# Per-tile residual loads and output stores, earlier weight splitting and a deeper gather ring in the shared-expert phase

A Trainium2 kernel in raw Bass, reviewed for correctness before it was run.

## The reference

~~~python
import numpy as np
import jax
import jax.numpy as jnp
def _softmax(x, axis=-1):
    return jax.nn.softmax(x, axis=axis)
def _gelu(x):
    return jax.nn.gelu(x, approximate=True)
def _silu(x):
    return jax.nn.silu(x)
def _sigmoid(x):
    return jax.nn.sigmoid(x)
def _layernorm(x, axis=-1, eps=1e-05):
    m = jnp.mean(x, axis=axis, keepdims=True)
    v = jnp.var(x, axis=axis, keepdims=True)
    return (x - m) / jnp.sqrt(v + eps)
def _scatter_add(tgt, idx, src, axis=0):
    return tgt.at[idx].add(src)
def _segment_sum(src, seg, n):
    return jax.ops.segment_sum(src, seg, n)
kernel_name = 'mk_recurrent_d2_jaxref_r8_6437e5'
def setup_inputs(seed: int=0):
    np.random.seed(seed)
    _w = jnp.asarray
    def _L0_attn_setup():
        import math
        import jax, jax.numpy as jnp
        import numpy as np
        HID = 256
        H = 16
        HKV = 8
        D = HID // H
        F = D
        SEQ = 256
        BATCH = 2
        THETA = 10000.0
        def _rotate_half(x):
            x1, x2 = (x[..., :x.shape[-1] // 2], x[..., x.shape[-1] // 2:])
            return jnp.concatenate((-x2, x1), axis=-1)
        def _softmax_kernel(x, R):
            n = jnp.sqrt(jnp.sum(x * x, axis=-1, keepdims=True))
            x = x / jnp.maximum(n, 1e-06)
            p = jnp.einsum('...d,ed->...e', x, R)
            feats = jnp.concatenate([jnp.sin(p), jnp.cos(p)], axis=-1)
            return feats / math.sqrt(F)
        key = jax.random.key(seed)
        ks = jax.random.split(key, 10)
        s = lambda k, shape, scale=0.02: jax.random.normal(k, shape, dtype=jnp.float32) * scale
        return {'hidden_states': jax.random.normal(ks[0], (BATCH, SEQ, HID), dtype=jnp.float32), 'Wq': s(ks[1], (HID, HID)), 'bq': s(ks[2], (HID,)), 'Wk': s(ks[3], (HKV * D, HID)), 'bk': s(ks[4], (HKV * D,)), 'Wv': s(ks[5], (HKV * D, HID)), 'bv': s(ks[6], (HKV * D,)), 'Wo': s(ks[7], (HID, HID)), 'bo': s(ks[8], (HID,)), 'rand_matrix': jax.random.normal(ks[9], (F // 2, D), dtype=jnp.float32)}
    _L0_attn_in = _L0_attn_setup()
    def _L0_ffn_setup():
        import jax, jax.numpy as jnp
        import numpy as np
        from functools import partial
        SEQ, BATCH, HIDDEN = (256, 4, 256)
        FFN = 176
        N_EXPERTS = 8
        TOP_K = 2
        EPS = 1e-20
        key = jax.random.key(seed)
        k0, k1, k2, k3 = jax.random.split(key, 4)
        x = jax.random.normal(k0, (SEQ, BATCH, HIDDEN), dtype=jnp.float32)
        wg = jax.random.normal(k1, (N_EXPERTS, HIDDEN), dtype=jnp.float32) * 0.02
        w1 = jax.random.normal(k2, (N_EXPERTS, HIDDEN, 2 * FFN), dtype=jnp.float32) * 0.02
        w2 = jax.random.normal(k3, (N_EXPERTS, FFN, HIDDEN), dtype=jnp.float32) * 0.02
        return {'x': x, 'wg': wg, 'w1': w1, 'w2': w2}
    _L0_ffn_in = _L0_ffn_setup()
    def _L1_attn_setup():
        import jax, jax.numpy as jnp
        import numpy as np
        N_HEADS = 16
        key = jax.random.key(seed)
        ks = jax.random.split(key, 9)
        B, S, D = (2, 256, 256)
        s = 0.02
        return {'X': jax.random.normal(ks[0], (B, S, D), jnp.float32), 'Wq': jax.random.normal(ks[1], (D, D), jnp.float32) * s, 'bq': jax.random.normal(ks[2], (D,), jnp.float32) * s, 'Wk': jax.random.normal(ks[3], (D, D), jnp.float32) * s, 'bk': jax.random.normal(ks[4], (D,), jnp.float32) * s, 'Wv': jax.random.normal(ks[5], (D, D), jnp.float32) * s, 'bv': jax.random.normal(ks[6], (D,), jnp.float32) * s, 'Wo': jax.random.normal(ks[7], (D, D), jnp.float32) * s, 'bo': jax.random.normal(ks[8], (D,), jnp.float32) * s}
    _L1_attn_in = _L1_attn_setup()
    def _L1_ffn_setup():
        import jax, jax.numpy as jnp
        import numpy as np
        B, S, H = (4, 128, 256)
        E, K, I, SI = (16, 4, 176, 704)
        def _silu_mul(gu, inter):
            return jax.nn.silu(gu[:, :inter]) * gu[:, inter:]
        key = jax.random.key(seed)
        ks = jax.random.split(key, 7)
        s = 0.02
        return {'hidden_states': jax.random.normal(ks[0], (B, S, H), jnp.float32), 'gate_w': jax.random.normal(ks[1], (E, H), jnp.float32) * s, 'expert_gate_up': jax.random.normal(ks[2], (E, 2 * I, H), jnp.float32) * s, 'expert_down': jax.random.normal(ks[3], (E, H, I), jnp.float32) * s, 'shared_gate_up': jax.random.normal(ks[4], (2 * SI, H), jnp.float32) * s, 'shared_down': jax.random.normal(ks[5], (H, SI), jnp.float32) * s, 'shared_gate_vec': jax.random.normal(ks[6], (1, H), jnp.float32) * s}
    _L1_ffn_in = _L1_ffn_setup()
    _d = {'L0_attn_hidden_states': _L0_attn_in['hidden_states'], 'L0_attn_Wq': _L0_attn_in['Wq'], 'L0_attn_bq': _L0_attn_in['bq'], 'L0_attn_Wk': _L0_attn_in['Wk'], 'L0_attn_bk': _L0_attn_in['bk'], 'L0_attn_Wv': _L0_attn_in['Wv'], 'L0_attn_bv': _L0_attn_in['bv'], 'L0_attn_Wo': _L0_attn_in['Wo'], 'L0_attn_bo': _L0_attn_in['bo'], 'L0_attn_rand_matrix': _L0_attn_in['rand_matrix'], 'L0_ffn_wg': _L0_ffn_in['wg'], 'L0_ffn_w1': _L0_ffn_in['w1'], 'L0_ffn_w2': _L0_ffn_in['w2'], 'L1_attn_Wq': _L1_attn_in['Wq'], 'L1_attn_bq': _L1_attn_in['bq'], 'L1_attn_Wk': _L1_attn_in['Wk'], 'L1_attn_bk': _L1_attn_in['bk'], 'L1_attn_Wv': _L1_attn_in['Wv'], 'L1_attn_bv': _L1_attn_in['bv'], 'L1_attn_Wo': _L1_attn_in['Wo'], 'L1_attn_bo': _L1_attn_in['bo'], 'L1_ffn_gate_w': _L1_ffn_in['gate_w'], 'L1_ffn_expert_gate_up': _L1_ffn_in['expert_gate_up'], 'L1_ffn_expert_down': _L1_ffn_in['expert_down'], 'L1_ffn_shared_gate_up': _L1_ffn_in['shared_gate_up'], 'L1_ffn_shared_down': _L1_ffn_in['shared_down'], 'L1_ffn_shared_gate_vec': _L1_ffn_in['shared_gate_vec']}
    _x0 = _d['L0_attn_hidden_states']
    _d['L0_attn_hidden_states'] = jax.random.normal(jax.random.fold_in(jax.random.key(seed), 1), (4, 1024, 256), dtype=_x0.dtype)
    del _x0
    return _d
def reference(L0_attn_hidden_states, L0_attn_Wq, L0_attn_bq, L0_attn_Wk, L0_attn_bk, L0_attn_Wv, L0_attn_bv, L0_attn_Wo, L0_attn_bo, L0_attn_rand_matrix, L0_ffn_wg, L0_ffn_w1, L0_ffn_w2, L1_attn_Wq, L1_attn_bq, L1_attn_Wk, L1_attn_bk, L1_attn_Wv, L1_attn_bv, L1_attn_Wo, L1_attn_bo, L1_ffn_gate_w, L1_ffn_expert_gate_up, L1_ffn_expert_down, L1_ffn_shared_gate_up, L1_ffn_shared_down, L1_ffn_shared_gate_vec):
    def _L0_attn_ref(hidden_states, Wq, bq, Wk, bk, Wv, bv, Wo, bo, rand_matrix):
        import math
        import jax, jax.numpy as jnp
        import numpy as np
        HID = 256
        H = 16
        HKV = 8
        D = HID // H
        F = D
        SEQ = 256
        BATCH = 2
        THETA = 10000.0
        def _rotate_half(x):
            x1, x2 = (x[..., :x.shape[-1] // 2], x[..., x.shape[-1] // 2:])
            return jnp.concatenate((-x2, x1), axis=-1)
        def _softmax_kernel(x, R):
            n = jnp.sqrt(jnp.sum(x * x, axis=-1, keepdims=True))
            x = x / jnp.maximum(n, 1e-06)
            p = jnp.einsum('...d,ed->...e', x, R)
            feats = jnp.concatenate([jnp.sin(p), jnp.cos(p)], axis=-1)
            return feats / math.sqrt(F)
        b, s, _ = hidden_states.shape
        q = (hidden_states @ Wq.T + bq).reshape(b, s, H, D).transpose(0, 2, 1, 3)
        k = (hidden_states @ Wk.T + bk).reshape(b, s, HKV, D).transpose(0, 2, 1, 3)
        v = (hidden_states @ Wv.T + bv).reshape(b, s, HKV, D).transpose(0, 2, 1, 3)
        inv_freq = 1.0 / THETA ** (jnp.arange(0, D, 2, dtype=jnp.float32) / D)
        freqs = jnp.arange(s, dtype=jnp.float32)[:, None] * inv_freq[None, :]
        emb = jnp.concatenate((freqs, freqs), axis=-1)
        cos = jnp.cos(emb)[None, None, :, :]
        sin = jnp.sin(emb)[None, None, :, :]
        q = q * cos + _rotate_half(q) * sin
        k = k * cos + _rotate_half(k) * sin
        rep = H // HKV
        k = jnp.repeat(k, rep, axis=1)
        v = jnp.repeat(v, rep, axis=1)
        qp = _softmax_kernel(q, rand_matrix)
        kp = _softmax_kernel(k, rand_matrix)
        kv = jnp.einsum('bhsf,bhsd->bsfd', kp, v)
        out = jnp.einsum('bhsf,bsfd->bhsd', qp, kv)
        out = out.reshape(b, s, HID)
        return out @ Wo.T + bo
    def _L0_ffn_ref(x, wg, w1, w2):
        import jax, jax.numpy as jnp
        import numpy as np
        from functools import partial
        SEQ, BATCH, HIDDEN = (256, 4, 256)
        FFN = 176
        N_EXPERTS = 8
        TOP_K = 2
        EPS = 1e-20
        S, B, H = x.shape
        T = B * S
        xt = jnp.transpose(x, (1, 0, 2)).reshape(T, H)
        logits = xt @ wg.T
        scores = jax.nn.softmax(logits, axis=-1)
        topk_w, topk_i = jax.lax.top_k(scores, TOP_K)
        topk_w = topk_w / (jnp.sum(topk_w, axis=-1, keepdims=True) + EPS)
        C = jnp.zeros((T, N_EXPERTS), dtype=xt.dtype)
        C = C.at[jnp.arange(T)[:, None], topk_i].add(topk_w)
        def step(acc, inputs):
            w1e, w2e, ce = inputs
            h = xt @ w1e
            a, b = jnp.split(h, 2, axis=-1)
            y = jax.nn.silu(a) * b @ w2e
            return (acc + ce[:, None] * y, None)
        out0 = jnp.zeros((T, H), dtype=xt.dtype)
        out, _ = jax.lax.scan(step, out0, (w1, w2, C.T))
        return jnp.transpose(out.reshape(B, S, H), (1, 0, 2))
    def _L1_attn_ref(X, Wq, bq, Wk, bk, Wv, bv, Wo, bo):
        import jax, jax.numpy as jnp
        import numpy as np
        N_HEADS = 16
        B, S, D = X.shape
        H = N_HEADS
        d_head = D // H
        scale = jnp.asarray(1.0 / np.sqrt(np.sqrt(d_head)), X.dtype)
        Q = (X @ Wq.T + bq).reshape(B, S, H, d_head) * scale
        K = (X @ Wk.T + bk).reshape(B, S, H, d_head) * scale
        V = (X @ Wv.T + bv).reshape(B, S, H, d_head)
        scores = jnp.einsum('bqhd,bkhd->bhqk', Q, K)
        causal = jnp.tril(jnp.ones((S, S), bool))
        scores = jnp.where(causal[None, None], scores, -jnp.inf)
        attn = jax.nn.softmax(scores.astype(jnp.float32), axis=-1).astype(X.dtype)
        out = jnp.einsum('bhqk,bkhd->bqhd', attn, V).reshape(B, S, D)
        return out @ Wo.T + bo
    def _L1_ffn_ref(hidden_states, gate_w, expert_gate_up, expert_down, shared_gate_up, shared_down, shared_gate_vec):
        import jax, jax.numpy as jnp
        import numpy as np
        B, S, H = (4, 128, 256)
        E, K, I, SI = (16, 4, 176, 704)
        def _silu_mul(gu, inter):
            return jax.nn.silu(gu[:, :inter]) * gu[:, inter:]
        orig_shape = hidden_states.shape
        x = hidden_states.reshape(-1, H)
        router_logits = x @ gate_w.T
        routing_probs = jax.nn.softmax(router_logits.astype(jnp.float32), axis=-1)
        topk_w, topk_idx = jax.lax.top_k(routing_probs, K)
        topk_w = topk_w / topk_w.sum(axis=-1, keepdims=True)
        topk_w = topk_w.astype(x.dtype)
        combine = (jax.nn.one_hot(topk_idx, E, dtype=x.dtype) * topk_w[..., None]).sum(1)
        shared = _silu_mul(x @ shared_gate_up.T, SI) @ shared_down.T
        shared = shared * jax.nn.sigmoid(x @ shared_gate_vec.T)
        def step(acc, ew):
            w_gu, w_d, cw = ew
            h = _silu_mul(x @ w_gu.T, I)
            return (acc + h @ w_d.T * cw[:, None], None)
        acc0 = jnp.zeros_like(x)
        sparse, _ = jax.lax.scan(step, acc0, (expert_gate_up, expert_down, combine.T))
        return (shared + sparse).reshape(orig_shape)
    x = L0_attn_hidden_states
    xn = _layernorm(x, axis=-1)
    s = _L0_attn_ref(xn, L0_attn_Wq, L0_attn_bq, L0_attn_Wk, L0_attn_bk, L0_attn_Wv, L0_attn_bv, L0_attn_Wo, L0_attn_bo, L0_attn_rand_matrix)
    g = _silu(_L0_ffn_ref(xn, L0_ffn_wg, L0_ffn_w1, L0_ffn_w2))
    x = x + s * g
    xn = _layernorm(x, axis=-1)
    s = _L1_attn_ref(xn, L1_attn_Wq, L1_attn_bq, L1_attn_Wk, L1_attn_bk, L1_attn_Wv, L1_attn_bv, L1_attn_Wo, L1_attn_bo)
    g = _silu(_L1_ffn_ref(xn, L1_ffn_gate_w, L1_ffn_expert_gate_up, L1_ffn_expert_down, L1_ffn_shared_gate_up, L1_ffn_shared_down, L1_ffn_shared_gate_vec))
    x = x + s * g
    return x
_drawn_inputs = setup_inputs
def setup_inputs(seed=0):
    import zlib
    import numpy as np
    out = dict(_drawn_inputs(seed))
    spreads = {}
    factors = {'L0_attn_Wq': 8.0,
     'L0_attn_bq': 8.0,
     'L0_attn_Wk': 8.0,
     'L0_attn_bk': 8.0,
     'L0_attn_Wv': 8.0,
     'L0_attn_bv': 8.0,
     'L0_attn_Wo': 8.0,
     'L0_attn_bo': 8.0,
     'L0_attn_rand_matrix': 8.0,
     'L0_ffn_wg': 8.0,
     'L0_ffn_w1': 8.0,
     'L0_ffn_w2': 8.0,
     'L1_attn_Wq': 8.0,
     'L1_attn_bq': 8.0,
     'L1_attn_Wk': 8.0,
     'L1_attn_Wv': 8.0,
     'L1_attn_bv': 8.0,
     'L1_attn_Wo': 8.0,
     'L1_attn_bo': 8.0,
     'L1_ffn_gate_w': 8.0,
     'L1_ffn_expert_gate_up': 8.0,
     'L1_ffn_expert_down': 8.0,
     'L1_ffn_shared_gate_up': 8.0,
     'L1_ffn_shared_down': 8.0,
     'L1_ffn_shared_gate_vec': 8.0}
    for name, (base, spread) in spreads.items():
        noise = np.random.default_rng([zlib.crc32(name.encode()), seed]).standard_normal(out[name].shape)
        drawn = base * np.exp(spread * noise) if base else spread * noise
        out[name] = jnp.asarray(drawn.astype(out[name].dtype))
    for name, factor in factors.items():
        out[name] = (out[name] * factor).astype(out[name].dtype)
    return out
~~~

## The kernel before

This version passed the check below.

Parts that the change does not touch are left out, as marked.

~~~python
from contextlib import ExitStack, contextmanager
import concourse.bass as bass
from concourse import mybir
F32 = mybir.dt.float32
F32R = mybir.dt.float32r
BF16 = mybir.dt.bfloat16
ALU = mybir.AluOpType
ACT = mybir.ActivationFunctionType
AX = mybir.AxisListType
P = 128
BATCH, SEQ, HID = 4, 1024, 256
TOKENS = BATCH * SEQ
TILES = TOKENS // P
KT = HID // P
CHUNK = 512
CHUNKS = TOKENS // CHUNK
TPC = CHUNK // P
HEADS, D = 16, 16
KV_HEADS = 8
QK_HEADS = HEADS + KV_HEADS
SHARE = -2.0 * (HEADS // KV_HEADS) / D
RF = D // 2
POS_TILES = SEQ // P
EPS = 1e-5
NEG = -1e30
ROUND = 1.5 * 2.0 ** 23
TWO_PI = 6.283185005187988
MID = 176
# ... lines 29 to 31 left out
SHARED = 704
MIDS = -(-SHARED // P)
HALF = MID // 2
WU = 2 * MID
WE = KT * WU + 2 * HID
WT = 2 * KT * P + HID
W0 = HID + 2 * KV_HEADS * D + E0
SLOTS0, SLOTS1 = TOKENS * TOP0 // P + E0 - 1, TOKENS * TOP1 // P + E1 - 1
EMPTY = [-(-s // TILES) for s in (SLOTS0, SLOTS1)]
GH = 4
GROUPS = HEADS // GH
STRIP = 32
QK_TILES = 2 * HID // P
STACK = 4 * D
ROWS = STACK + 2
ROUNDS = GROUPS * BATCH
PADDED = 96
SPAN = SEQ // CHUNK
# ... lines 50 to 58 left out
def new_semaphore(nc, ctx, name):
    handle = ctx.enter_context(nc.semaphore(name))
# ... lines 61 to 77 left out
def tile_statistics(nc, ctx, tag, x_sb, mean_rstd):
    stats = ctx.enter_context(nc.sbuf_tensor(f"{tag}_stats", [P, 2, 6], F32))
    stats_step, aggr_step = new_semaphore(nc, ctx, f"{tag}_stats_step"), new_semaphore(nc, ctx, f"{tag}_aggr_step")
# ... lines 81 to 85 left out
def standardise(nc, tag, mean_rstd, statistics, load=None, shared=None):
    LOADS = TILES // 4
    with phase(nc, shared) as (ctx, block):
        def sem(name):
            return new_semaphore(nc, ctx, f"{tag}_{name}")
# ... lines 91 to 114 left out
def split_weights(nc, tag, pairs, loads, scale=(), shared=None):
    with phase(nc, shared) as (ctx, block):
        w_in = new_semaphore(nc, ctx, f"{tag}_w_in")
        hi_done = new_semaphore(nc, ctx, f"{tag}_hi_done")
        lo_done = new_semaphore(nc, ctx, f"{tag}_lo_done")
        scaled = new_semaphore(nc, ctx, f"{tag}_scaled")
        @block.sync
        def _(sp):
            for dst, src in loads:
                sp.dma_start(dst, src).then_inc(w_in, 16)
        @block.vector
        def _(dve):
            dve.wait_ge(w_in, 16 * len(loads))
            for dst, src, factor in scale:
                dve.tensor_scalar(dst, src, factor, None, ALU.mult).then_inc(scaled, 1)
            if scale:
                dve.wait_ge(scaled, len(scale))
            for raw, hi, lo in pairs:
                dve.tensor_copy(hi, raw).then_inc(hi_done, 1)
            for n, (raw, hi, lo) in enumerate(pairs):
                dve.wait_ge(hi_done, n + 1)
                dve.tensor_tensor(lo, raw, hi.bitcast(F32), ALU.subtract).then_inc(lo_done, 1)
            if pairs:
                dve.wait_ge(lo_done, len(pairs))
# ... lines 139 to 160 left out
def first_attention(nc, x_sb, rows, mean_rstd, xs_dram, logits, w_all, bias, cos, sin, rblk, ident, o_dram, shared=None):
    NQ, NQK = HEADS * D, QK_HEADS * D
    NE = E0
    with phase(nc, shared) as (ctx, block):
        def sem(name):
            return new_semaphore(nc, ctx, f"fa_{name}")
        def sb(name, shape, dt=F32):
            return ctx.enter_context(nc.sbuf_tensor(f"fa_{name}", shape, dt))
        def ps(name, shape, n):
            return [ctx.enter_context(nc.psum_tensor(f"fa_{name}{i}", shape, F32)) for i in range(n)]
        BATCHED = 4
# ... lines 172 to 182 left out
        A = sb("A", [P, 2, HEADS, KV_HEADS])
# ... lines 184 to 195 left out
        def _(sp):
# ... lines 197 to 200 left out
            def empty(t, i, b):
                for xs, wide in zip(xs_dram, EMPTY):
                    sp.dma_start(xs.rearrange("(p t) n -> p t n", p=P)[:, bass.ds(t * wide, wide), :].rearrange("p t n -> p (t n)"),
                                 blank[:, 0:wide * HID]).then_inc(emptied, 16)
            def store(t, i, b):
                seq = sp.snap(b) if not isinstance(b, int) else b
                sp.wait_ge(out_done, t + 1)
                sp.dma_start(o_dram[bass.ds(seq, 1), :, i * P:(i + 1) * P, :].rearrange("b h s d -> s (b h) d"),
                             out[:, i % 2, :].rearrange("p (h d) -> p h d", d=D)).then_inc(stored[i % 2], 16)
            in_steps(sp, (0, empty), (1, keep), (13, store), first=16)
            sp.wait_ge(emptied, 32 * TILES)
            for i in range(2):
                sp.wait_ge(kept[i], 8 * TILES)
                sp.wait_ge(stored[i], 8 * TILES)
        @block.vector
        def _(dve):
# ... lines 217 to 287 left out
        def _(act):
# ... lines 289 to 332 left out
            def take_out(t, i, b):
                act.wait_ge(sums_done, t + 1)
                if late(t, 2):
                    act.wait_ge(stored[i % 2], (t - i % 2) * 8)
                act.activation(out[:, i % 2, :], psO[:, 0:NQ], ACT.Copy).then_inc(out_done, 1)
            in_steps(act, (0, high_half), (1, take_qkv), (9, sines), (1, take_v), (1, keep_logits), (2, keep_rotT), (12, take_out),
# ... lines 339 to 404 left out
def project_second(nc, x_sb, mean_rstd, XT_hi, XT_lo, logits, w_qk, w_vr, bias_qk, bias_v, ident, qk_dram, v_dram, xt_dram, shared=None):
    BUFS = 4
    QK_LAG = 5
    assert BUFS == TPC == QK_TILES
    NV = HID + RW1
    with phase(nc, shared) as (ctx, block):
        def sem(name):
            return new_semaphore(nc, ctx, f"ps_{name}")
        def sb(name, shape, dt=F32):
            return ctx.enter_context(nc.sbuf_tensor(f"ps_{name}", shape, dt))
        def ps(name, shape, n):
            return [ctx.enter_context(nc.psum_tensor(f"ps_{name}{i}", shape, F32)) for i in range(n)]
# ... lines 417 to 459 left out
        def _(act):
# ... lines 461 to 482 left out
            in_steps(act, (0, high_half), (QK_LAG, qk_high_half), (2, keep_logits), (QK_LAG + 1, save))
            act.wait_ge(saved, 32 * CHUNKS)
        @block.gpsimd
        def _(pool):
# ... lines 487 to 523 left out
        def _(sp):
# ... lines 525 to 530 left out
            def store_qk(k, i, b):
# ... lines 532 to 535 left out
                for half, st in enumerate((qk_hi, qk_lo)):
                    dst = qk_dram[half, side].rearrange("(b g) r n -> b (g r) n", g=GROUPS)[bass.ds(b, 1), rows, first:first + CHUNK]
                    sp.dma_start(dst.rearrange("a r n -> r (a n)"), st[:, m, :].bitcast(F32)).then_inc(qk_stored[m], 16)
            def keep_rows(t, i, b):
                sp.wait_ge(xn_done, t + 1)
# ... lines 541 to 547 left out
def route(nc, tag, logits, E, TOP, guard, NT, before, every, tile_ids, pos, wts, te, sig=None, shared=None):
    T = TILES
    with phase(nc, shared) as (ctx, block):
        def sem(name):
            return new_semaphore(nc, ctx, f"{tag}_{name}")
        def sb(name, shape, dt=F32):
            return ctx.enter_context(nc.sbuf_tensor(f"{tag}_{name}", shape, dt))
# ... lines 555 to 561 left out
        psR = ctx.enter_context(nc.psum_tensor(f"{tag}_psR", [P, CHUNK], F32))
# ... lines 563 to 571 left out
        def _(dve):
            s = Steps(dve, steps)
            s.link(dve.tensor_reduce(top[:, :], logits[:, :, 0:E], AX.X, ALU.max))
            dve.tensor_tensor(prob[:, :, :], logits[:, :, 0:E], over(top[:, :]), ALU.subtract).then_inc(shifted, 1)
            dve.wait_ge(exp_done, 1)
            s.link(dve.tensor_reduce(total[:, :], prob[:, :, :], AX.X, ALU.add))
# ... lines 578 to 661 left out
def sparse_experts(nc, tag, E, NT, te, w_hi, w_lo, xs_dram, ys_dram, ident, shared=None):
    XR, YR = 4, 4
    with phase(nc, shared) as (ctx, block):
        def sem(name):
            return new_semaphore(nc, ctx, f"{tag}_{name}")
        def sb(name, shape, dt=F32):
            return ctx.enter_context(nc.sbuf_tensor(f"{tag}_{name}", shape, dt))
        def ps(name):
            return [ctx.enter_context(nc.psum_tensor(f"{tag}_{name}{i}", [P, CHUNK], F32)) for i in range(2)]
# ... lines 671 to 680 left out
        def _(sp):
            def load(t, i, b):
# ... lines 683 to 685 left out
                sp.dma_start(xs[:, i % XR, :], xs_dram.rearrange("(t p) n -> t p n", p=P)[bass.ds(row, 1)]
                             .rearrange("a p n -> p (a n)")).then_inc(x_in[i % XR], 16)
            def store(t, i, b):
                row = sp.snap(t) if not isinstance(t, int) else t
                sp.wait_ge(y_out, t + 1)
                sp.dma_start(ys_dram.rearrange("(t p) n -> t p n", p=P)[bass.ds(row, 1)].rearrange("a p n -> p (a n)"),
                             ys[:, i % YR, :]).then_inc(stored[i % YR], 16)
            in_steps(sp, (0, load), (XR + 3, store), tiles=NT)
            for i in range(YR):
                sp.wait_ge(stored[i], 16 * len(range(i, NT, YR)))
        @block.tensor
        def _(pe):
# ... lines 698 to 758 left out
        def _(dve):
# ... lines 760 to 774 left out
            def take(t, i, b):
                dve.wait_ge(down_done, t + 1)
                if late(t, YR):
                    dve.wait_ge(stored[i % YR], (t - i % YR) * 4)
                dve.tensor_copy(ys[:, i % YR, :], psY[i % 2][:, 0:HID]).then_inc(y_out, 1)
            in_steps(dve, (0, x_low), (1, gated), (2, h_low), (3, take), tiles=NT)
def gather(pool, y_dram, pos, dst, tile, TOP, got):
    for k in range(TOP):
        pool.indirect_dma_start(dst[:, k, :], None, y_dram, bass.IndirectOffsetOnAxis(pos[:, tile, k:k + 1], 0)).then_inc(got, 16)
def gate_first(nc, tag, y_dram, pos, wts, got, x_sb, s_sb, x1_dram, count, shared=None):
    with phase(nc, shared) as (ctx, block):
        def sem(name):
            return new_semaphore(nc, ctx, f"{tag}_{name}")
        R, STEP = len(got), 4
        y = ctx.enter_context(nc.sbuf_tensor(f"{tag}_y", [P, R, TOP0, HID], F32))
        c = ctx.enter_context(nc.sbuf_tensor(f"{tag}_c", [P, 2, HID], F32))
        first_done, comb_done, gate_done, mul_done, sum_done, stored = (
            sem(x) for x in ("first_done", "comb_done", "gate_done", "mul_done", "sum_done", "stored"))
        @block.gpsimd
        def _(pool):
            for t in range(TILES):
                if t >= R:
                    pool.wait_ge(comb_done, t - R + 1)
                gather(pool, y_dram, pos, y[:, t % R, :, :], t, TOP0, got[t % R])
        @block.scalar
        def _(act):
            for t in range(TILES + 1):
                if t < TILES:
                    act.wait_ge(got[t % R], 16 * TOP0 * (t // R + 1))
                    if t >= 2:
                        act.wait_ge(mul_done, t - 1)
# ... lines 806 to 810 left out
        def _(dve):
            for t in range(TILES + 1):
# ... lines 813 to 817 left out
                if t:
# ... lines 819 to 821 left out
                    dve.wait_ge(mul_done, u + 1)
                    dve.tensor_tensor(x_sb[:, u, :], s_sb[:, u, :], x_sb[:, u, :], ALU.add).then_inc(sum_done, 1)
                    dve.wait_ge(sum_done, u + 1)
                    count(dve, u)
        @block.sync
        def _(sp):
            for t in range(TILES // STEP):
                sp.wait_ge(sum_done, (t + 1) * STEP)
                sp.dma_start(x1_dram[t * STEP:(t + 1) * STEP].rearrange("t p n -> p t n"), x_sb[:, t * STEP:(t + 1) * STEP, :])\
                    .then_inc(stored, 16)
            sp.wait_ge(stored, 16 * (TILES // STEP))
def shared_and_gate(nc, tag, w_dram, xt_dram, y_dram, pos, wts, got, sig, x_dram, s_dram, out_dram, shared=None):
    NM = MIDS
    with phase(nc, shared) as (ctx, block):
        def sem(name):
            return new_semaphore(nc, ctx, f"{tag}_{name}")
        def sb(name, shape, dt=F32):
            return ctx.enter_context(nc.sbuf_tensor(f"{tag}_{name}", shape, dt))
        RAW, R = 6, len(got)
        raw = sb("raw", [P, RAW, WT])
        w_hi, w_lo = sb("w_hi", [P, NM, WT], F32R), sb("w_lo", [P, NM, WT], F32R)
        X_hi, X_lo = sb("X_hi", [P, 2, KT, CHUNK], F32R), sb("X_lo", [P, 2, KT, CHUNK], F32R)
        h = sb("h", [P, 2, CHUNK])
        h_hi, h_lo = sb("h_hi", [P, 2, CHUNK], F32R), sb("h_lo", [P, 2, CHUNK], F32R)
        y = sb("y", [P, R, TOP1, HID])
        c = sb("c", [P, TPC, HID])
        xt, stt = sb("xt", [P, 2, TPC, HID]), sb("stt", [P, 2, TPC, HID])
        psG, psU = ([ctx.enter_context(nc.psum_tensor(f"{tag}_{n}{i}", [P, CHUNK], F32)) for i in range(2)] for n in ("psG", "psU"))
        psY = [ctx.enter_context(nc.psum_tensor(f"{tag}_psY{i}", [P, TPC, HID], F32)) for i in range(2)]
        w_in = [sem(f"w_in{i}") for i in range(RAW)]
        xt_in, g_in, stored = ([sem(f"{n}{i}") for i in range(2)] for n in ("xt_in", "g_in", "stored"))
        (hiw_done, low_done, up_done, silu_done, h_done, hi_done, lo_done, down_done, y_done, first_done, part_done, comb_done,
         gate_done, mul_done, sum_done) = (sem(x) for x in (
             "hiw_done", "low_done", "up_done", "silu_done", "h_done", "hi_done", "lo_done", "down_done", "y_done", "first_done",
             "part_done", "comb_done", "gate_done", "mul_done", "sum_done"))
        N = CHUNKS * NM
        @block.sync
        def _(sp):
            def features(g):
                if g >= 2:
                    sp.wait_ge(up_done, (g - 1) * NM)
                for half, X in enumerate((X_hi, X_lo)):
                    sp.dma_start(X[:, g % 2, :, :].bitcast(F32), xt_dram[half, g]).then_inc(xt_in[g % 2], 16)
            def residual(g):
                if g >= 2:
                    sp.wait_ge(stored[g % 2], 16 * (g // 2))
                for src, dst in ((x_dram, xt), (s_dram, stt)):
                    sp.dma_start(dst[:, g % 2, :, :], src[g * TPC:(g + 1) * TPC].rearrange("t p n -> p t n")).then_inc(g_in[g % 2], 16)
            def store(g):
                sp.wait_ge(sum_done, (g + 1) * TPC)
                sp.dma_start(out_dram[g * TPC:(g + 1) * TPC].rearrange("t p n -> p t n"), xt[:, g % 2, :, :])\
                    .then_inc(stored[g % 2], 16)
            features(0)
            for w in range(NM):
                sp.dma_start(raw[:, w, :], w_dram[w]).then_inc(w_in[w], 16)
            features(1)
            residual(0)
            residual(1)
            for g in range(CHUNKS):
                if g + 2 < CHUNKS:
                    features(g + 2)
                store(g)
                if g + 2 < CHUNKS:
                    residual(g + 2)
            for i in range(2):
                sp.wait_ge(stored[i], 16 * CHUNKS // 2)
        @block.gpsimd
        def _(pool):
            for t in range(TILES):
                if t >= R:
                    pool.wait_ge(part_done, (t - R + 1) * (TOP1 - 1))
                gather(pool, y_dram, pos, y[:, t % R, :, :], t, TOP1, got[t % R])
        @block.scalar
        def _(act):
            def weights(w):
                act.wait_ge(w_in[w], 16)
                act.activation(w_hi[:, w, :], raw[:, w, :], ACT.Copy).then_inc(hiw_done, 1)
            def tile(g, j):
                n, b = g * NM + j, (g * NM + j) % 2
                act.wait_ge(up_done, n + 1)
                if n >= 2:
                    act.wait_ge(lo_done, n - 1)
                act.activation(h[:, b, :], psG[b][:, :], ACT.Silu).then_inc(silu_done, 1)
            def high(g, j):
                n, b = g * NM + j, (g * NM + j) % 2
                act.wait_ge(h_done, n + 1)
                if n >= 2:
                    act.wait_ge(down_done, n - 1)
                act.activation(h_hi[:, b, :], h[:, b, :], ACT.Copy).then_inc(hi_done, 1)
            def first(t):
                act.wait_ge(got[t % R], 16 * TOP1 * (t // R + 1))
                if t >= TPC:
                    act.wait_ge(mul_done, t - TPC + 1)
                act.activation(c[:, t % TPC, :], y[:, t % R, 0, :], ACT.Copy, scale=wts[:, t, 0:1]).then_inc(first_done, 1)
            def gate(t):
                act.wait_ge(comb_done, t + 1)
                act.activation(c[:, t % TPC, :], c[:, t % TPC, :], ACT.Silu).then_inc(gate_done, 1)
            for g in range(CHUNKS):
                for j in range(NM):
                    if g == 0:
                        weights(j)
                    tile(g, j)
                    if g and j < TPC:
                        gate((g - 1) * TPC + j)
                    high(g, j)
                    if j >= NM - TPC:
                        first(g * TPC + j - (NM - TPC))
            for q in range(TPC):
                gate((CHUNKS - 1) * TPC + q)
        @block.vector
        def _(dve):
            def weights(w):
                dve.wait_ge(hiw_done, w + 1)
                dve.tensor_tensor(w_lo[:, w, :], raw[:, w, :], w_hi[:, w, :].bitcast(F32), ALU.subtract).then_inc(low_done, 1)
            def gated(g, j):
                n, b = g * NM + j, (g * NM + j) % 2
                dve.wait_ge(silu_done, n + 1)
                dve.tensor_tensor(h[:, b, :], h[:, b, :], psU[b][:, :], ALU.mult).then_inc(h_done, 1)
            def low(g, j):
                n, b = g * NM + j, (g * NM + j) % 2
                dve.wait_ge(hi_done, n + 1)
                if n >= 2:
                    dve.wait_ge(down_done, n - 1)
                dve.tensor_tensor(h_lo[:, b, :], h[:, b, :], h_hi[:, b, :].bitcast(F32), ALU.subtract).then_inc(lo_done, 1)
            def parts(t):
                dve.wait_ge(first_done, t + 1)
                a = c[:, t % TPC, :]
                for k in range(1, TOP1):
                    dve.scalar_tensor_tensor(a, y[:, t % R, k, :], wts[:, t, k:k + 1], a, ALU.mult, ALU.add).then_inc(part_done, 1)
                    dve.wait_ge(part_done, t * (TOP1 - 1) + k)
            def collect(t):
                dve.wait_ge(y_done, t // TPC + 1)
                a = c[:, t % TPC, :]
                dve.scalar_tensor_tensor(a, psY[t // TPC % 2][:, t % TPC, :], sig[:, t:t + 1], a, ALU.mult, ALU.add)\
                   .then_inc(comb_done, 1)
            def finish(t):
                g, q = divmod(t, TPC)
                dve.wait_ge(gate_done, t + 1)
                dve.wait_ge(g_in[g % 2], 32 * (g // 2 + 1))
                s, x = stt[:, g % 2, q, :], xt[:, g % 2, q, :]
                dve.tensor_tensor(s, s, c[:, q, :], ALU.mult).then_inc(mul_done, 1)
                dve.wait_ge(mul_done, t + 1)
                dve.tensor_tensor(x, x, s, ALU.add).then_inc(sum_done, 1)
            for g in range(CHUNKS):
                for j in range(NM):
                    if g == 0:
                        weights(j)
                    gated(g, j)
                    if g and j < TPC:
                        collect((g - 1) * TPC + j)
                    low(g, j)
                    if g and j < TPC:
                        finish((g - 1) * TPC + j)
                    if j >= NM - TPC:
                        parts(g * TPC + j - (NM - TPC))
            for q in range(TPC):
                collect((CHUNKS - 1) * TPC + q)
            for q in range(TPC):
                finish((CHUNKS - 1) * TPC + q)
        @block.tensor
        def _(pe):
            def up(g, j):
                n, b = g * NM + j, (g * NM + j) % 2
                if g == 0:
                    pe.wait_ge(low_done, j + 1)
                if j == 0:
                    pe.wait_ge(xt_in[g % 2], 32 * (g // 2 + 1))
                if n >= 2:
                    pe.wait_ge(h_done, n - 1)
# ... lines 991 to 995 left out
            def down(g, j):
                n, b = g * NM + j, (g * NM + j) % 2
                pe.wait_ge(lo_done, n + 1)
                if j == 0 and g >= 2:
                    pe.wait_ge(comb_done, (g - 1) * TPC)
                for m in range(TPC):
                    ins = three_passes(pe, psY[g % 2][:, m, :], lambda k: h_hi[:, b, m * P:(m + 1) * P],
                                       lambda k: h_lo[:, b, m * P:(m + 1) * P],
                                       lambda k: w_hi[:, j, 2 * KT * P:WT], lambda k: w_lo[:, j, 2 * KT * P:WT], 1,
                                       first=j == 0 and m % 2 == 0, last=j == NM - 1, check=True)
                ins.then_inc(down_done, 1)
                if j == NM - 1:
                    pe.wait_ge(down_done, n + 1)
                    pe.sem_inc(y_done, 1)
            for n in range(N + 1):
                if n < N:
                    up(*divmod(n, NM))
                if n:
                    down(*divmod(n - 1, NM))
def causal_attention(nc, qk_dram, v_dram, ident, mask_qk, ident_b, m_dram, ao_dram, pos, rows, xs_dram, sent, shared=None):
    SLOTS = 3
    with phase(nc, shared) as (ctx, block):
        def sem(name):
            return new_semaphore(nc, ctx, f"ca_{name}")
        def sb(name, shape, dt=F32):
            return ctx.enter_context(nc.sbuf_tensor(f"ca_{name}", shape, dt))
        QS, KS = sb("QS", [PADDED, SLOTS, GH, SEQ], F32R), sb("KS", [PADDED, SLOTS, GH, SEQ], F32R)
        zero_rows = sb("zero_rows", [2, CHUNK])
        VA = sb("VA", [P, SLOTS, POS_TILES, GH * STRIP])
        PT = sb("PT", [P, 2, GH, CHUNK])
# ... lines 1026 to 1028 left out
        NU = len(units)
        steps = [(c, kt, max(kt * P - c * CHUNK, 0)) for c in range(SPAN) for kt in range((c + 1) * TPC)]
        NS = len(steps)
        cut_steps = [s for s, (c, kt, _) in enumerate(steps) if kt * P >= c * CHUNK]
        WHOLE, FIRST = 7, NU * 7 // 16
        ORDER = "0u1u2u3uv"
        ahead = [list(range(FIRST + (NU - FIRST) * s // WHOLE, FIRST + (NU - FIRST) * (s + 1) // WHOLE)) if s < WHOLE else
                 list(range(FIRST * (s - WHOLE) // (NS - WHOLE), FIRST * (s - WHOLE + 1) // (NS - WHOLE))) for s in range(NS)]
        assert NS * GH % SLOTS == 0
        last_step = [max(s for s, (c, _, _) in enumerate(steps) if c == cc) for cc in range(SPAN)]
        part = sb("part", [P, SPAN, GH, POS_TILES])
        maxima = sb("maxima", [P, GH, POS_TILES])
        NR = GH * POS_TILES
        m_f, m_hi, m_lo = sb("m_f", [NR, P]), sb("m_hi", [NR, P], F32R), sb("m_lo", [NR, P], F32R)
        OT = sb("OT", [P, CHUNK])
# ... lines 1044 to 1046 left out
        psM = [ctx.enter_context(nc.psum_tensor(f"ca_psM{i}", [P, CHUNK], F32)) for i in range(SLOTS)]
        psS = [ctx.enter_context(nc.psum_tensor(f"ca_psS{i}", [P, CHUNK], F32)) for i in range(SLOTS)]
        psO = ctx.enter_context(nc.psum_tensor("ca_psO", [P, CHUNK], F32))
        psX = ctx.enter_context(nc.psum_tensor("ca_psX", [P, CHUNK], F32))
        (ones_done, zeros_done, unit_done, unit_out, whole_done, mT_done, m_neg, mhi_done, mlo_done, s_done, exp_done, cut_done, pv_done,
         ot_out, oT_done, sum_done, o_out, m_kept) = (sem(x) for x in (
             "ones_done", "zeros_done", "unit_done", "unit_out", "whole_done", "mT_done", "m_neg", "mhi_done", "mlo_done",
             "s_done", "exp_done", "cut_done", "pv_done", "ot_out", "oT_done", "sum_done", "o_out", "m_kept"))
        stack_in = [sem(f"stack_in{i}") for i in range(SLOTS)]
        m_in = [sem(f"m_in{i}") for i in range(SLOTS)]
        ao_stored = [sem("ao_stored0"), sem("ao_stored1")]
        LOADS = 10
# ... lines 1059 to 1067 left out
        def first(n):
            return isinstance(n, int) and n == 0
        @block.sync
        def _(sp):
            def pull(n, slot):
                at = sp.snap(n) if not isinstance(n, int) else n
                if not (isinstance(n, int) and n < SLOTS):
                    sp.wait_ge(oT_done, (n - SLOTS + 1) * SPAN)
                for side, dst, order in ((0, QS, (0, 0, 1, 1)), (1, KS, (0, 1, 0, 1))):
                    for r, half in enumerate(order):
                        sp.dma_start(dst[r * D:(r + 1) * D, slot, :, :].bitcast(F32),
# ... lines 1079 to 1143 left out
        def _(dve):
# ... lines 1145 to 1172 left out
            def divide(n, c):
                dve.wait_ge(oT_done, n * SPAN + c + 1)
                o4 = psX[:, :].rearrange("p (q h d) -> p q h d", q=TPC, h=GH)
                dve.reciprocal(rsum[:, :, :], o4[:, :, :, D]).then_inc(sum_done, 1)
                dve.wait_ge(sum_done, n * SPAN + c + 1)
                if not first(n):
                    dve.wait_ge(ao_stored[c], n * 16)
# ... lines 1180 to 1318 left out
def project_out(nc, tag, o_tile, keep, s_dram, ident, wo_dram, bo_dram, scale, E, w_dram, w_hi, w_lo, shared=None):
    with phase(nc, shared) as (ctx, block):
        def sem(name):
            return new_semaphore(nc, ctx, f"{tag}_{name}")
        def sb(name, shape):
            return ctx.enter_context(nc.sbuf_tensor(f"{tag}_{name}", shape, F32))
        BUFS, RAW = 4, 2
        APART = TILES // E
# ... lines 1327 to 1332 left out
        psT = [ctx.enter_context(nc.psum_tensor(f"{tag}_psT{i}", [P, HID], F32)) for i in range(2)]
        psS = [ctx.enter_context(nc.psum_tensor(f"{tag}_psS{i}", [P, HID], F32)) for i in range(2)]
# ... lines 1335 to 1341 left out
        def _(sp):
            def load(t, i, b):
                if late(t, BUFS):
                    sp.wait_ge(oT_done, t - (BUFS - 1))
                src = o_tile(b, i)
                sp.dma_start(o_st[:, i % BUFS, :].rearrange("p (g n) -> p g n", g=src.shape[1]), src)\
                    .then_inc(staged[i % BUFS], 16)
            def weights(t, i, b):
                if i % APART:
                    return
                e = expert(t, b, i)
                at = sp.snap(e) if not isinstance(e, int) else e
                r = i // APART % RAW
                if late(t, RAW * APART):
                    sp.wait_ge(low_done, e - (RAW - 1))
                sp.dma_start(raw[:, r, :], w_dram[bass.ds(at, 1)].rearrange("a p n -> p (a n)")).then_inc(raw_in[r], 16)
            sp.dma_start(wo[:], wo_dram).then_inc(wo_in, 16)
            sp.dma_start(bo[:], bo_dram.partition_broadcast(P)).then_inc(bo_in, 16)
            in_steps(sp, (0, load), (0, weights))
        @block.tensor
        def _(pe):
# ... lines 1363 to 1379 left out
        def _(act):
# ... lines 1381 to 1385 left out
            def high(t, i, b):
# ... lines 1387 to 1390 left out
                act.wait_ge(raw_in[r], (e - r) * (16 // RAW) + 16)
                act.activation(w_hi[:, bass.ds(e, 1), :].rearrange("p a n -> p (a n)"), raw[:, r, :], ACT.Copy).then_inc(hiw_done, 1)
            def store(t, i, b):
                row = act.snap(t) if not isinstance(t, int) else t
                act.wait_ge(s_out, t + 1)
                act.dma_start(s_dram[bass.ds(row, 1), :, :].rearrange("a p n -> p (a n)"), s_sb[:, i % BUFS, :])\
                   .then_inc(stored[i % BUFS], 16)
            if keep is not None:
                in_steps(act, (0, take), (0, high))
            else:
                in_steps(act, (0, take), (0, high), (2, store))
                for i in range(BUFS):
                    act.wait_ge(stored[i], 16 * TILES // BUFS)
        @block.vector
        def _(dve):
            def add_bias(t, i, b):
                dve.wait_ge(s_done, t + 1)
                if keep is None and late(t, BUFS):
                    dve.wait_ge(stored[i % BUFS], (t - i % BUFS) * 4)
                dst = s_sb[:, i % BUFS, :] if keep is None else tile_of(keep, t)
                dve.scalar_tensor_tensor(dst, psS[i % 2][:], scale, bo[:], ALU.mult, ALU.add).then_inc(s_out, 1)
            def low(t, i, b):
                if i % APART:
# ... lines 1414 to 1417 left out
                dve.wait_ge(hiw_done, e + 1)
                dve.tensor_tensor(w_lo[:, one, :].rearrange("p a n -> p (a n)"), raw[:, r, :],
                                  w_hi[:, one, :].rearrange("p a n -> p (a n)").bitcast(F32), ALU.subtract).then_inc(low_done, 1)
            dve.wait_ge(bo_in, 16)
            in_steps(dve, (1, add_bias), (0, low))
            dve.wait_ge(low_done, E)
def build(nc, a, out):
    x_v = a["x"].rearrange("(t p) n -> t p n", p=P)
    out_v = out.rearrange("b (t p) n -> (b t) p n", p=P)
    def dram(name, shape):
        return nc.dram_tensor(name, shape, F32, kind="Internal").ap()
# ... lines 1429 to 1433 left out
    ao_dram = dram("ao_scratch", [ROUNDS, POS_TILES, P, GH * D])
    x1_dram = dram("x1_scratch", [TILES, P, HID])
    xt_dram = dram("xt_scratch", [2, CHUNKS, P, KT, CHUNK])
    xs_dram = [dram(f"xs{n}_scratch", [EMPTY[n] * TILES * P, HID]) for n in range(2)]
    ys_dram = [dram(f"ys{n}_scratch", [s * P, HID]) for n, s in enumerate((SLOTS0, SLOTS1))]
    with ExitStack() as top:
        def sb(ctx, name, shape, dt=F32):
            return ctx.enter_context(nc.sbuf_tensor(name, shape, dt))
        ident = sb(top, "ident", [P, P])
        mean_rstd = sb(top, "mean_rstd", [P, TILES, 2])
        logits = sb(top, "logits", [P, TILES, RW1])
        before, every = sb(top, "before", [P, P]), sb(top, "every", [P, P])
        tile_ids = sb(top, "tile_ids", [1, SLOTS1])
        pos = [sb(top, f"pos{n}", [P, TILES, k], mybir.dt.uint32) for n, k in enumerate((TOP0, TOP1))]
        wts = [sb(top, f"wts{n}", [P, TILES, k]) for n, k in enumerate((TOP0, TOP1))]
        te = [sb(top, f"te{n}", [1, s], mybir.dt.int32) for n, s in enumerate((SLOTS0, SLOTS1))]
        sig = sb(top, "sig", [P, TILES])
        sent = [[new_semaphore(nc, top, f"sent{n}_{i}") for i in range(8)] for n in range(2)]
        got = [[new_semaphore(nc, top, f"got{n}_{i}") for i in range(4)] for n in range(2)]
        def row(ap):
            return ap.rearrange("(a n) -> a n", a=1)
        with ExitStack() as held:
            x_sb = sb(held, "x_sb", [P, TILES, HID])
            with ExitStack() as first:
                s0 = sb(first, "s0", [P, TILES, HID])
                with ExitStack() as c2:
                    xn = sb(c2, "xn0", [P, TILES, HID])
                    with ExitStack() as c3:
                        w_raw = sb(c3, "wqkvr0_raw", [P, KT, W0])
                        w_all = [sb(c3, f"wqkvr0_{half}", [P, KT, W0], F32R) for half in ("hi", "lo")]
                        rblk, bias_raw = sb(c3, "rblk", [P, 64]), sb(c3, "bias0_raw", [2, W0])
                        cos, sin = sb(c3, "cos", [P, POS_TILES, D]), sb(c3, "sin", [P, POS_TILES, D])
                        with phase(nc) as start:
                            split_weights(nc, "w0", [(w_raw[:], w_all[0][:], w_all[1][:])], [
                                (ident[:], a["ident"]), (w_raw[:], a["wqkvr0"]), (rblk[:], a["rblk"]),
                                (bias_raw[:], a["bias0"].partition_broadcast(2)), (cos[:], a["cos"]), (sin[:], a["sin"]), (before[:], a["before"]),
                                (every[:], a["every"]), (tile_ids[:], row(a["tile_ids"]))], shared=start)
# ... lines 1471 to 1476 left out
                    w_hi, w_lo = (c2.enter_context(t) for t in (nc.sbuf_tensor("ffn0_hi", [P, E0, WE], F32R),
                                                                nc.sbuf_tensor("ffn0_lo", [P, E0, WE], F32R)))
# ... lines 1479 to 1491 left out
                with phase(nc) as middle:
                    statistics = tile_statistics(nc, middle[0], "ln1", x_sb, mean_rstd)
                    gate_first(nc, "g0", ys_dram[0], pos[0], wts[0], got[0], x_sb, s0, x1_dram, statistics[0], middle)
                    split_weights(nc, "w1", [(w_raw[:, :, 0:2 * HID], wqk[0][:], wqk[1][:]),
                                             (w_raw[:, :, 2 * HID:], wvr[0][:], wvr[1][:])],
# ... lines 1497 to 1511 left out
        with ExitStack() as c:
# ... lines 1513 to 1516 left out
            sparse_experts(nc, "f1", E1, SLOTS1, te[1], w_hi, w_lo, xs_dram[1], ys_dram[1], ident)
        shared_and_gate(nc, "g1", a["shared1"], xt_dram, ys_dram[1], pos[1], wts[1], got[1], sig, x1_dram, s1_dram, out_v)
def masks(nc, ident_b, mask_qk, shared=None):
    with phase(nc, shared) as (ctx, block):
        filled = new_semaphore(nc, ctx, "mk_filled")
        done = new_semaphore(nc, ctx, "mk_done")
# ... lines 1523 to 1533 left out
def kernel(**inputs):
# ... lines 1535 to 1579 left out
    aps = {k: nc.dram_tensor(f"in_{k}", v.shape, mybir.dt.from_np(v.dtype), kind="ExternalInput").ap() for k, v in a.items()}
    out = nc.dram_tensor("out_0", (BATCH, SEQ, HID), F32, kind="ExternalOutput").ap()
# ... lines 1582 to 1585 left out
~~~

## The change

The last phase, `shared_and_gate`, is made finer-grained so that loads, stores and compute overlap better. Residual loads and output stores move from chunks of four tiles to single tiles, so a slot of `xt` and `stt` is refilled soon after its own tile has been stored. The first weight block is loaded ahead of the features, and the high/low weight splitting runs two blocks ahead through `AHEAD`. The ring of gathered expert rows grows from four to eight tiles.

~~~diff
--- before.py
+++ after.py
@@ -848,44 +848,49 @@
         xt, stt = sb("xt", [P, 2, TPC, HID]), sb("stt", [P, 2, TPC, HID])
         psG, psU = ([ctx.enter_context(nc.psum_tensor(f"{tag}_{n}{i}", [P, CHUNK], F32)) for i in range(2)] for n in ("psG", "psU"))
         psY = [ctx.enter_context(nc.psum_tensor(f"{tag}_psY{i}", [P, TPC, HID], F32)) for i in range(2)]
         w_in = [sem(f"w_in{i}") for i in range(RAW)]
-        xt_in, g_in, stored = ([sem(f"{n}{i}") for i in range(2)] for n in ("xt_in", "g_in", "stored"))
+        xt_in, stored = ([sem(f"{n}{i}") for i in range(2)] for n in ("xt_in", "stored"))
+        g_in = [[sem(f"g_in{i}_{q}") for q in range(TPC)] for i in range(2)]
         (hiw_done, low_done, up_done, silu_done, h_done, hi_done, lo_done, down_done, y_done, first_done, part_done, comb_done,
          gate_done, mul_done, sum_done) = (sem(x) for x in (
              "hiw_done", "low_done", "up_done", "silu_done", "h_done", "hi_done", "lo_done", "down_done", "y_done", "first_done",
              "part_done", "comb_done", "gate_done", "mul_done", "sum_done"))
         N = CHUNKS * NM
+        AHEAD = [list(range(3))] + [[j + 2] if j + 2 < NM else [] for j in range(1, NM)]
         @block.sync
         def _(sp):
             def features(g):
                 if g >= 2:
                     sp.wait_ge(up_done, (g - 1) * NM)
                 for half, X in enumerate((X_hi, X_lo)):
                     sp.dma_start(X[:, g % 2, :, :].bitcast(F32), xt_dram[half, g]).then_inc(xt_in[g % 2], 16)
-            def residual(g):
+            def residual(t):
+                g, q = divmod(t, TPC)
                 if g >= 2:
-                    sp.wait_ge(stored[g % 2], 16 * (g // 2))
+                    sp.wait_ge(stored[g % 2], 16 * (g // 2 - 1) * TPC + 16 * q + 16)
                 for src, dst in ((x_dram, xt), (s_dram, stt)):
-                    sp.dma_start(dst[:, g % 2, :, :], src[g * TPC:(g + 1) * TPC].rearrange("t p n -> p t n")).then_inc(g_in[g % 2], 16)
-            def store(g):
-                sp.wait_ge(sum_done, (g + 1) * TPC)
-                sp.dma_start(out_dram[g * TPC:(g + 1) * TPC].rearrange("t p n -> p t n"), xt[:, g % 2, :, :])\
-                    .then_inc(stored[g % 2], 16)
+                    sp.dma_start(dst[:, g % 2, q, :], src[t]).then_inc(g_in[g % 2][q], 16)
+            def store(t):
+                g, q = divmod(t, TPC)
+                sp.wait_ge(sum_done, t + 1)
+                sp.dma_start(out_dram[t], xt[:, g % 2, q, :]).then_inc(stored[g % 2], 16)
+            sp.dma_start(raw[:, 0, :], w_dram[0]).then_inc(w_in[0], 16)
             features(0)
-            for w in range(NM):
+            for w in range(1, NM):
                 sp.dma_start(raw[:, w, :], w_dram[w]).then_inc(w_in[w], 16)
             features(1)
-            residual(0)
-            residual(1)
+            for t in range(2 * TPC):
+                residual(t)
             for g in range(CHUNKS):
                 if g + 2 < CHUNKS:
                     features(g + 2)
-                store(g)
-                if g + 2 < CHUNKS:
-                    residual(g + 2)
+                for t in range(g * TPC, (g + 1) * TPC):
+                    store(t)
+                    if t >= 1 and t + 2 * TPC - 1 < TILES:
+                        residual(t + 2 * TPC - 1)
             for i in range(2):
-                sp.wait_ge(stored[i], 16 * CHUNKS // 2)
+                sp.wait_ge(stored[i], 16 * TILES // 2)
         @block.gpsimd
         def _(pool):
             for t in range(TILES):
                 if t >= R:
@@ -918,9 +923,10 @@
                 act.activation(c[:, t % TPC, :], c[:, t % TPC, :], ACT.Silu).then_inc(gate_done, 1)
             for g in range(CHUNKS):
                 for j in range(NM):
                     if g == 0:
-                        weights(j)
+                        for w in AHEAD[j]:
+                            weights(w)
                     tile(g, j)
                     if g and j < TPC:
                         gate((g - 1) * TPC + j)
                     high(g, j)
@@ -956,17 +962,18 @@
                    .then_inc(comb_done, 1)
             def finish(t):
                 g, q = divmod(t, TPC)
                 dve.wait_ge(gate_done, t + 1)
-                dve.wait_ge(g_in[g % 2], 32 * (g // 2 + 1))
+                dve.wait_ge(g_in[g % 2][q], 32 * (g // 2 + 1))
                 s, x = stt[:, g % 2, q, :], xt[:, g % 2, q, :]
                 dve.tensor_tensor(s, s, c[:, q, :], ALU.mult).then_inc(mul_done, 1)
                 dve.wait_ge(mul_done, t + 1)
                 dve.tensor_tensor(x, x, s, ALU.add).then_inc(sum_done, 1)
             for g in range(CHUNKS):
                 for j in range(NM):
                     if g == 0:
-                        weights(j)
+                        for w in AHEAD[j]:
+                            weights(w)
                     gated(g, j)
                     if g and j < TPC:
                         collect((g - 1) * TPC + j)
                     low(g, j)
@@ -1448,9 +1455,9 @@
         wts = [sb(top, f"wts{n}", [P, TILES, k]) for n, k in enumerate((TOP0, TOP1))]
         te = [sb(top, f"te{n}", [1, s], mybir.dt.int32) for n, s in enumerate((SLOTS0, SLOTS1))]
         sig = sb(top, "sig", [P, TILES])
         sent = [[new_semaphore(nc, top, f"sent{n}_{i}") for i in range(8)] for n in range(2)]
-        got = [[new_semaphore(nc, top, f"got{n}_{i}") for i in range(4)] for n in range(2)]
+        got = [[new_semaphore(nc, top, f"got{n}_{i}") for i in range(4 + 4 * n)] for n in range(2)]
         def row(ap):
             return ap.rearrange("(a n) -> a n", a=1)
         with ExitStack() as held:
             x_sb = sb(held, "x_sb", [P, TILES, HID])
~~~

## The check

The check is the build for the chip, then a run in the instruction-level simulator with its race detector on. The run must end, and the outputs must be finite and agree with the reference within bounds. The ways it can end:

A. it passes
B. a data race: two accesses to the same memory (SBUF, PSUM or DRAM) that nothing orders, a PSUM bank conflict among them
C. a semaphore race: a wait that different increments can meet, or an increment or clear that is not ordered with a wait and can change what the wait sees
D. deadlock or hang: instructions wait on each other for ever, whether the build finds the cycle, the simulator stops, or the run times out
E. NaN or inf turns up in an output or on the way
F. wrong values: finite, but they differ from the reference by more than the check allows
G. a read of memory that was never written or still holds another tile's data, or an access out of bounds
H. the build refuses the kernel: no space, an operand or instruction that the hardware rules do not allow, or a check of the builder such as low-precision accumulation
I. the chip stops the program with an error

## The review, before the run

Constants used: `TILES`=32, `TPC`=4, `CHUNKS`=8, `NM`=6, `TOP1`=4.

**Least trusted: `stored` in `residual` and `store`.** Slot `xt[:, g % 2, q, :]` is read by the store DMA of tile t and overwritten by the load DMA of tile t+8. The only wait meant to order that read before that write is `sp.wait_ge(stored[g % 2], 16 * (g // 2 - 1) * TPC + 16 * q + 16)`.

Before the change, each semaphore received one store per chunk. The next store on it could not be issued until the earlier one had been waited for, so every wait equalled all increments issued. Now four tile stores of one chunk share a semaphore, and SP issues `store(t)` before `residual(t + 2 * TPC - 1)`, which waits for store t-1.

- t=0: `store(0)` is issued and no residual follows.
- t=1: `store(1)` is issued, then `residual(8)` has g=2, q=0 and waits `stored[0] >= 16`.
- Up to 32 increments are then in flight on `stored[0]`, 16 from each store. Nothing orders the completion of store 0 before that of store 1, because `store(1)` waits only for `sum_done`.
- Fifteen increments from store 0 and one from store 1 meet the wait while store 0 may still be reading `xt[:, 0, 0, :]`. `residual(8)` would then overwrite it.

The same happens at q=1, 2 and 3 of each chunk while residuals remain. Only q=0 is clean, because its wait covers the last store on the other parity's semaphore. The Trainium skill's DMA page says that completion is not FIFO per issuing engine, and that each in-flight slot needs its own semaphore. The rings elsewhere in the kernel follow that rule (`stored[i % YR]`, `qk_stored[m]`, `ao_stored[c]`), and this change splits `g_in` by `q` but leaves `stored` by parity. A race detector should object to a wait that different increments can meet.

**Checked and found safe**
- `g_in[g % 2][q]`: two loads give 32 per use and the wait is `32 * (g // 2 + 1)`. The next pair is issued after `store(t)` waited on `sum_done`, which follows `finish(t)`'s own wait.
- `stt` reuse: SP has passed `sum_done >= t + 1` before `residual(t + 8)`, so the DVE reads are finished.
- Residual coverage: 0..7 come up front and t=1..24 gives 8..31, so each tile is loaded once. The final wait `16 * TILES // 2` = 256 equals 16 stores of 16 per parity.
- `AHEAD` is `[[0,1,2],[3],[4],[5],[],[]]`. Each weight is split once and in order on both ACT and DVE, so `hiw_done >= w + 1` and PE's `low_done >= j + 1` still hold.
- Deadlock over weights: ACT needs only `w_in` for weights 0 to 2, DVE only `hiw_done`, and PE starts at `low_done >= 1`.
- Deadlock over SP: `residual(t + 7)` waits on a store already issued. `finish(t)` needs the residual issued after `store(t - 7)`, whose sum is earlier. `features(g + 2)` waits on `up_done` of chunk g, whose collects and finishes rely on residuals already issued.
- Gather ring with R=8: Pool waits `part_done >= (t - 7) * 3`, which is the end of `parts(t - 8)`. ACT's read of k=0 precedes it through `first_done`. `got[t % 8]` counts 64 per use.
- Space: `y` grows from 16 to 32 KiB per partition. The phase totals about 134 KiB, plus a few KiB of top-level tensors, under the roughly 208 KiB usable.
- Semaphores: ten are added, and this phase declares 33 of its own beside 28 top-level ones.
- Shapes: `src[t]` and `out_dram[t]` are `[P, HID]`, matching `dst[:, g % 2, q, :]`. PSUM use and arithmetic are unchanged.

The remaining chance of passing is that the detector treats DMAs of one queue as completing in order.

A 0.11, B 0.07, C 0.76, D 0.02, E 0.005, F 0.015, G 0.005, H 0.01, I 0.005

Forecast: C.

## The result

The version failed with a semaphore race.

~~~text
SemaphoreRace: SP (I-19336) waits for semaphore $216 g1_stored0 >= 16, which can be met by SP (I-19332) (incremented it to 16) and also by SP (I-19334) (incremented it to 32): on hardware the wait may pass after either.
~~~

## The repair

A later version passed the same check. Against the failing version:

~~~diff
--- before.py
+++ after.py
@@ -843,59 +843,60 @@
         X_hi, X_lo = sb("X_hi", [P, 2, KT, CHUNK], F32R), sb("X_lo", [P, 2, KT, CHUNK], F32R)
         h = sb("h", [P, 2, CHUNK])
         h_hi, h_lo = sb("h_hi", [P, 2, CHUNK], F32R), sb("h_lo", [P, 2, CHUNK], F32R)
         y = sb("y", [P, R, TOP1, HID])
         c = sb("c", [P, TPC, HID])
         xt, stt = sb("xt", [P, 2, TPC, HID]), sb("stt", [P, 2, TPC, HID])
         psG, psU = ([ctx.enter_context(nc.psum_tensor(f"{tag}_{n}{i}", [P, CHUNK], F32)) for i in range(2)] for n in ("psG", "psU"))
         psY = [ctx.enter_context(nc.psum_tensor(f"{tag}_psY{i}", [P, TPC, HID], F32)) for i in range(2)]
         w_in = [sem(f"w_in{i}") for i in range(RAW)]
-        xt_in, stored = ([sem(f"{n}{i}") for i in range(2)] for n in ("xt_in", "stored"))
-        g_in = [[sem(f"g_in{i}_{q}") for q in range(TPC)] for i in range(2)]
+        xt_in = [sem(f"xt_in{i}") for i in range(2)]
+        g_in, stored = ([[sem(f"{n}{i}_{q}") for q in range(TPC)] for i in range(2)] for n in ("g_in", "stored"))
         (hiw_done, low_done, up_done, silu_done, h_done, hi_done, lo_done, down_done, y_done, first_done, part_done, comb_done,
          gate_done, mul_done, sum_done) = (sem(x) for x in (
              "hiw_done", "low_done", "up_done", "silu_done", "h_done", "hi_done", "lo_done", "down_done", "y_done", "first_done",
              "part_done", "comb_done", "gate_done", "mul_done", "sum_done"))
         N = CHUNKS * NM
         AHEAD = [list(range(3))] + [[j + 2] if j + 2 < NM else [] for j in range(1, NM)]
         @block.sync
         def _(sp):
             def features(g):
                 if g >= 2:
                     sp.wait_ge(up_done, (g - 1) * NM)
                 for half, X in enumerate((X_hi, X_lo)):
                     sp.dma_start(X[:, g % 2, :, :].bitcast(F32), xt_dram[half, g]).then_inc(xt_in[g % 2], 16)
             def residual(t):
                 g, q = divmod(t, TPC)
                 if g >= 2:
-                    sp.wait_ge(stored[g % 2], 16 * (g // 2 - 1) * TPC + 16 * q + 16)
+                    sp.wait_ge(stored[g % 2][q], 16 * (g // 2))
                 for src, dst in ((x_dram, xt), (s_dram, stt)):
                     sp.dma_start(dst[:, g % 2, q, :], src[t]).then_inc(g_in[g % 2][q], 16)
             def store(t):
                 g, q = divmod(t, TPC)
                 sp.wait_ge(sum_done, t + 1)
-                sp.dma_start(out_dram[t], xt[:, g % 2, q, :]).then_inc(stored[g % 2], 16)
+                sp.dma_start(out_dram[t], xt[:, g % 2, q, :]).then_inc(stored[g % 2][q], 16)
             sp.dma_start(raw[:, 0, :], w_dram[0]).then_inc(w_in[0], 16)
             features(0)
             for w in range(1, NM):
                 sp.dma_start(raw[:, w, :], w_dram[w]).then_inc(w_in[w], 16)
             features(1)
             for t in range(2 * TPC):
                 residual(t)
             for g in range(CHUNKS):
                 if g + 2 < CHUNKS:
                     features(g + 2)
                 for t in range(g * TPC, (g + 1) * TPC):
                     store(t)
                     if t >= 1 and t + 2 * TPC - 1 < TILES:
                         residual(t + 2 * TPC - 1)
             for i in range(2):
-                sp.wait_ge(stored[i], 16 * TILES // 2)
+                for q in range(TPC):
+                    sp.wait_ge(stored[i][q], 16 * CHUNKS // 2)
         @block.gpsimd
         def _(pool):
             for t in range(TILES):
                 if t >= R:
                     pool.wait_ge(part_done, (t - R + 1) * (TOP1 - 1))
                 gather(pool, y_dram, pos, y[:, t % R, :, :], t, TOP1, got[t % R])
         @block.scalar
         def _(act):
             def weights(w):
~~~

## Why

The fault is that one semaphore counts four stores which may be in flight together. The failing version stores each tile with `sp.dma_start(out_dram[t], xt[:, g % 2, q, :]).then_inc(stored[g % 2], 16)`. It refills a slot after `sp.wait_ge(stored[g % 2], 16 * (g // 2 - 1) * TPC + 16 * q + 16)`. That sum reads the count as if stores finished in the order of issue.

The message can be counted out. On `stored[0]` a wait for 16 arises only where g=2 and q=0, which is `residual(8)`. The final wait asks for 256. In the main loop SP issues:

1. At t=0 it issues `store(0)`. No residual follows, because of `t >= 1`.
2. At t=1 it issues `store(1)`, which waits only for `sum_done >= 2`.
3. Still at t=1 it calls `residual(8)`, which waits for `stored[0] >= 16`.

When SP reaches that wait, two stores have been issued and up to 32 increments are coming. In order of issue `store(0)` brings the count to 16 and `store(1)` to 32, which matches the two increments named. SP waited for neither store before issuing the other, so either may satisfy the wait, which is what the tool says. The Trainium skill's "DMA: Bandwidth & Descriptors" adds that each engine a DMA uses adds its own single step as its share lands, so a mixture of both stores could also reach 16.

The same pattern recurs. Residual waits follow stores t=1 to 24. At t=2, stores 0 to 2 can bring 48 while `residual(9)` waits for 32. At t=3 the figures are 64 and 48. At t=4, `store(4)` goes to the other parity, and `residual(11)` waits for 64 out of 64, so that wait is sound. By this count 18 of the 24 waits are ambiguous, namely those where t is not a multiple of 4. The tool reported only the first.

The earlier version used the same two semaphores safely. It made one store per chunk, and `residual(g + 2)` waited for everything issued on that parity.

In the repair three places work together:

- `stored` becomes a grid indexed by parity and q.
- The increment moves to `stored[g % 2][q]`.
- The wait becomes `sp.wait_ge(stored[g % 2][q], 16 * (g // 2))`.

For `residual(8)`, only `store(0)` has been issued on `stored[0][0]`. The next user is `store(8)`, issued after that wait. Each wait therefore equals all increments issued so far, and only the completed store can meet it. This is a cure: the refill now waits for the store that read its own slot.

The final loop over q follows from the split. Each semaphore receives four stores, or 64, which equals `16 * CHUNKS // 2`. The regrouping of `xt_in` and `g_in` in the declarations changes nothing about them. `AHEAD`, the early load of weight 0 and the eight `got[1]` semaphores are left unchanged by the repair, and that version passed, so they are not part of the fault.

Calling `residual(t + 2 * TPC - 1)` before `store(t)` would also make each wait equal all increments issued, without more semaphores. It would make SP sit through each of stores 0 to 23 before issuing the next. This is not run.

The evidence does not settle whether any byte would have been wrong, since the run ended at the race, nor what the change does for speed.

## On a chip

On a chip the wait can really pass early: the Trainium skill's "DMA: Bandwidth & Descriptors" says that two DMAs in flight on one semaphore can fill each other's count, and reports stale data on trn2 from it. Whether output bytes would be spoilt here is not shown. The page also says that on one queue of one engine an earlier descriptor has finished reading by the time a later one completes, which may protect the slot if store and refill put each partition on the same engine, and nothing shown establishes that for the store.

## The review in hindsight

The review was right in cause and letter. What decided it was comparing the wait value with the increments already issued at that point: "Up to 32 increments are then in flight on `stored[0]`, 16 from each store" against a wait for 16. It named the same wait and the same two stores that the message reports. The comparison with the old code, where "every wait equalled all increments issued", showed why the same semaphores had been safe before.

One sentence goes further than its support: "`residual(8)` would then overwrite it." Both the store and the refill are issued by SP, and the review did not weigh the rule that, on one queue of one engine, an earlier descriptor has finished reading by the time a later one completes. That the wait can pass early is supported; whether an overwrite can follow is not settled. This does not affect the forecast, since the check objects to the wait itself.

## What to carry to other kernels

When one large DMA is split into several smaller ones, go back to every semaphore they increment. At each wait, add up all increments that may have been issued by then; if the sum exceeds the awaited value and comes from DMAs that nothing orders, different increments can meet the wait. Give each slot in flight its own semaphore, as the repair does for `stored`, and recount the final waits.
